# Filler matmuls ahead of four PE phases, and a later slot for the key-norm step in the projection block

A Trainium2 kernel in raw Bass, reviewed for correctness before it was run.

## The reference

~~~python
import numpy as np
import jax
import jax.numpy as jnp
def _softmax(x, axis=-1):
    return jax.nn.softmax(x, axis=axis)
def _gelu(x):
    return jax.nn.gelu(x, approximate=True)
def _silu(x):
    return jax.nn.silu(x)
def _sigmoid(x):
    return jax.nn.sigmoid(x)
def _layernorm(x, axis=-1, eps=1e-05):
    m = jnp.mean(x, axis=axis, keepdims=True)
    v = jnp.var(x, axis=axis, keepdims=True)
    return (x - m) / jnp.sqrt(v + eps)
def _scatter_add(tgt, idx, src, axis=0):
    return tgt.at[idx].add(src)
def _segment_sum(src, seg, n):
    return jax.ops.segment_sum(src, seg, n)
kernel_name = 'mk_vit_tower_d2_tok_img256_r4_9a2f83'
def setup_inputs(seed: int=0):
    np.random.seed(seed)
    _w = jnp.asarray
    def _rec_inputs():
        import jax
        import jax.numpy as jnp
        _rk = jax.random.key(seed)
        x = -7.10856e-05 + 0.999911 * jax.random.normal(jax.random.fold_in(_rk, 1), (4, 64, 128, 64), jnp.float32)
        return x
    x = _rec_inputs()
    def _L0_tok_setup():
        import jax, jax.numpy as jnp
        import numpy as np
        PATCH_LEN = 16
        STRIDE = 8
        PAD = 8
        key = jax.random.key(seed)
        k1, k2 = jax.random.split(key)
        x = jax.random.normal(k1, (32, 64, 128, 64), dtype=jnp.float32)
        in_feat = 64 * (PATCH_LEN // 2 + 1) * 2
        W = jax.random.normal(k2, (64, in_feat), dtype=jnp.float32) * 0.02
        return {'x': x, 'W': W}
    _L0_tok_all = _L0_tok_setup()
    _L0_tok_in = {k: v for k, v in _L0_tok_all.items() if k in ('W',)}
    del _L0_tok_all
    def _L0_attn_setup():
        import jax, jax.numpy as jnp
        import numpy as np
        import math
        B, T, D_MODEL = (1, 512, 64)
        N_Q, N_KV = (16, 1)
        D_HEAD = D_MODEL // N_KV
        QPG = N_Q // N_KV
        ROPE_BASE = 10000.0
        WINDOW = 128
        EPS = 1.1920929e-07
        NEG = -1e+30
        def _rope(x, base=ROPE_BASE):
            t, d = (x.shape[-2], x.shape[-1])
            freqs = base ** (-2.0 * jnp.arange(d // 2, dtype=jnp.float32) / d)
            theta = jnp.arange(t, dtype=jnp.float32)[:, None] * freqs[None, :]
            cos, sin = (jnp.cos(theta), jnp.sin(theta))
            x1, x2 = (x[..., 0::2], x[..., 1::2])
            r1 = x1 * cos - x2 * sin
            r2 = x1 * sin + x2 * cos
            return jnp.stack([r1, r2], axis=-1).reshape(x.shape)
        def _rmsnorm(x, w):
            return x * jax.lax.rsqrt(jnp.mean(x * x, axis=-1, keepdims=True) + EPS) * w
        key = jax.random.key(seed)
        k0, k1, k2, k3 = jax.random.split(key, 4)
        x = jax.random.normal(k0, (B, T, D_MODEL), dtype=jnp.float32)
        wq = jax.random.normal(k1, (QPG * N_KV * D_HEAD, D_MODEL), dtype=jnp.float32) * 0.02
        wkv = jax.random.normal(k2, (2 * D_HEAD * N_KV, D_MODEL), dtype=jnp.float32) * 0.02
        wo = jax.random.normal(k3, (D_MODEL, D_HEAD * N_Q * N_KV), dtype=jnp.float32) * 0.02
        q_norm_w = jnp.ones((D_HEAD,), dtype=jnp.float32)
        k_norm_w = jnp.ones((D_HEAD,), dtype=jnp.float32)
        return {'x': x, 'wq': wq, 'wkv': wkv, 'wo': wo, 'q_norm_w': q_norm_w, 'k_norm_w': k_norm_w}
    _L0_attn_all = _L0_attn_setup()
    _L0_attn_in = {k: v for k, v in _L0_attn_all.items() if k in ('wq', 'wkv', 'wo', 'q_norm_w', 'k_norm_w')}
    del _L0_attn_all
    def _L0_ffn_setup():
        import jax, jax.numpy as jnp
        import numpy as np
        NUM_EXPERTS = 8
        TOP_K = 2
        B, S, D = (8, 2048, 64)
        def _moe(tokens, router_w, w1, b1, w2, b2):
            N = tokens.shape[0]
            E = router_w.shape[0]
            logits = tokens.astype(jnp.float32) @ router_w.astype(jnp.float32).T
            probs = jax.nn.softmax(logits, axis=-1)
            rw, re = jax.lax.top_k(probs, TOP_K)
            if TOP_K > 1:
                rw = rw / jnp.maximum(rw.sum(-1, keepdims=True), 1e-12)
            rw = rw.astype(tokens.dtype)
            combine = jnp.zeros((N, E), tokens.dtype).at[jnp.arange(N)[:, None], re].set(rw)
            out = tokens
            for e in range(E):
                h = jax.nn.gelu(tokens @ w1[e] + b1[e], approximate=False)
                y = h @ w2[e] + b2[e]
                out = out + combine[:, e:e + 1] * y
            return out
        key = jax.random.key(seed)
        ks = jax.random.split(key, 4)
        scale = 1.0 / np.sqrt(D).astype(np.float32)
        return {'input_embeddings': jax.random.normal(ks[0], (B, S, D), jnp.float32), 'router_w': jax.random.normal(ks[1], (NUM_EXPERTS, D), jnp.float32) * scale, 'w1': jax.random.normal(ks[2], (NUM_EXPERTS, D, D), jnp.float32) * scale, 'b1': jnp.zeros((NUM_EXPERTS, D), jnp.float32), 'w2': jax.random.normal(ks[3], (NUM_EXPERTS, D, D), jnp.float32) * scale, 'b2': jnp.zeros((NUM_EXPERTS, D), jnp.float32)}
    _L0_ffn_all = _L0_ffn_setup()
    _L0_ffn_in = {k: v for k, v in _L0_ffn_all.items() if k in ('router_w', 'w1', 'b1', 'w2', 'b2')}
    del _L0_ffn_all
    def _L1_attn_setup():
        import jax, jax.numpy as jnp
        import numpy as np
        BN_EPS = 1e-05
        key = jax.random.key(seed)
        ks = jax.random.split(key, 12)
        B, N, d_e, d_a = (16, 512, 64, 64)
        s_e = 1.0 / np.sqrt(d_e)
        return {'x': jax.random.normal(ks[0], (B, N, d_e), dtype=jnp.float32), 'Wq': jax.random.uniform(ks[1], (d_e, d_a), jnp.float32, -s_e, s_e), 'bq': jax.random.uniform(ks[2], (d_a,), jnp.float32, -s_e, s_e), 'Wk': jax.random.uniform(ks[3], (d_e, d_a), jnp.float32, -s_e, s_e), 'bk': jax.random.uniform(ks[4], (d_a,), jnp.float32, -s_e, s_e), 'Wv': jax.random.uniform(ks[5], (d_e, d_e), jnp.float32, -s_e, s_e), 'bv': jax.random.uniform(ks[6], (d_e,), jnp.float32, -s_e, s_e), 'Wl': jax.random.uniform(ks[7], (d_e, d_e), jnp.float32, -s_e, s_e), 'bl': jax.random.uniform(ks[8], (d_e,), jnp.float32, -s_e, s_e), 'gamma': jnp.ones((d_e,), jnp.float32), 'beta': jnp.zeros((d_e,), jnp.float32)}
    _L1_attn_all = _L1_attn_setup()
    _L1_attn_in = {k: v for k, v in _L1_attn_all.items() if k in ('Wq', 'bq', 'Wk', 'bk', 'Wv', 'bv', 'Wl', 'bl', 'gamma', 'beta')}
    del _L1_attn_all
    def _L1_ffn_setup():
        import math
        import jax, jax.numpy as jnp
        import numpy as np
        CAPACITY_FACTOR = 1.25
        key = jax.random.key(seed)
        ks = jax.random.split(key, 5)
        B, L, D, F, E = (8, 2048, 64, 256, 8)
        h = jax.random.normal(ks[0], (B, L, D), dtype=jnp.float32)
        gate_w = jax.random.normal(ks[1], (D, E), dtype=jnp.float32) * 0.02
        gate_b = jnp.zeros((E,), dtype=jnp.float32)
        w1 = jax.random.normal(ks[2], (E, D, F), dtype=jnp.float32) * (1.0 / math.sqrt(D))
        b1 = jnp.zeros((E, F), dtype=jnp.float32)
        w2 = jax.random.normal(ks[3], (E, F, D), dtype=jnp.float32) * (1.0 / math.sqrt(F))
        b2 = jnp.zeros((E, D), dtype=jnp.float32)
        return {'h': h, 'gate_w': gate_w, 'gate_b': gate_b, 'w1': w1, 'b1': b1, 'w2': w2, 'b2': b2}
    _L1_ffn_all = _L1_ffn_setup()
    _L1_ffn_in = {k: v for k, v in _L1_ffn_all.items() if k in ('gate_w', 'gate_b', 'w1', 'b1', 'w2', 'b2')}
    del _L1_ffn_all
    return {'x': x, 'L0_tok_W': _L0_tok_in['W'], 'L0_attn_wq': _L0_attn_in['wq'], 'L0_attn_wkv': _L0_attn_in['wkv'], 'L0_attn_wo': _L0_attn_in['wo'], 'L0_attn_q_norm_w': _L0_attn_in['q_norm_w'], 'L0_attn_k_norm_w': _L0_attn_in['k_norm_w'], 'L0_ffn_router_w': _L0_ffn_in['router_w'], 'L0_ffn_w1': _L0_ffn_in['w1'], 'L0_ffn_b1': _L0_ffn_in['b1'], 'L0_ffn_w2': _L0_ffn_in['w2'], 'L0_ffn_b2': _L0_ffn_in['b2'], 'L1_attn_Wq': _L1_attn_in['Wq'], 'L1_attn_bq': _L1_attn_in['bq'], 'L1_attn_Wk': _L1_attn_in['Wk'], 'L1_attn_bk': _L1_attn_in['bk'], 'L1_attn_Wv': _L1_attn_in['Wv'], 'L1_attn_bv': _L1_attn_in['bv'], 'L1_attn_Wl': _L1_attn_in['Wl'], 'L1_attn_bl': _L1_attn_in['bl'], 'L1_attn_gamma': _L1_attn_in['gamma'], 'L1_attn_beta': _L1_attn_in['beta'], 'L1_ffn_gate_w': _L1_ffn_in['gate_w'], 'L1_ffn_gate_b': _L1_ffn_in['gate_b'], 'L1_ffn_w1': _L1_ffn_in['w1'], 'L1_ffn_b1': _L1_ffn_in['b1'], 'L1_ffn_w2': _L1_ffn_in['w2'], 'L1_ffn_b2': _L1_ffn_in['b2']}
def reference(x, L0_tok_W, L0_attn_wq, L0_attn_wkv, L0_attn_wo, L0_attn_q_norm_w, L0_attn_k_norm_w, L0_ffn_router_w, L0_ffn_w1, L0_ffn_b1, L0_ffn_w2, L0_ffn_b2, L1_attn_Wq, L1_attn_bq, L1_attn_Wk, L1_attn_bk, L1_attn_Wv, L1_attn_bv, L1_attn_Wl, L1_attn_bl, L1_attn_gamma, L1_attn_beta, L1_ffn_gate_w, L1_ffn_gate_b, L1_ffn_w1, L1_ffn_b1, L1_ffn_w2, L1_ffn_b2):
    import jax
    import jax.numpy as jnp
    def _L0_tok_ref(x, W):
        import jax, jax.numpy as jnp
        import numpy as np
        PATCH_LEN = 16
        STRIDE = 8
        PAD = 8
        B, C, T, V = x.shape
        xp = jnp.pad(x, ((0, 0), (0, 0), (0, PAD), (0, 0)), mode='edge')
        Tp = T + PAD
        N = (Tp - PATCH_LEN) // STRIDE + 1
        idx = jnp.arange(N)[:, None] * STRIDE + jnp.arange(PATCH_LEN)[None, :]
        patches = xp[:, :, idx, :]
        patches = jnp.transpose(patches, (0, 4, 2, 3, 1))
        xf = jnp.fft.rfft(patches, axis=-2, norm='ortho')
        F = xf.shape[-2]
        x_real = xf.real.reshape(B, V, N, F * C)
        x_imag = xf.imag.reshape(B, V, N, F * C)
        x_emb = jnp.concatenate([x_real, x_imag], axis=-1)
        x_emb = x_emb @ W.T
        return x_emb.reshape(B, V * N, -1)
    def _L0_attn_ref(x, wq, wkv, wo, q_norm_w, k_norm_w):
        import jax, jax.numpy as jnp
        import numpy as np
        import math
        B, T, D_MODEL = (1, 512, 64)
        N_Q, N_KV = (16, 1)
        D_HEAD = D_MODEL // N_KV
        QPG = N_Q // N_KV
        ROPE_BASE = 10000.0
        WINDOW = 128
        EPS = 1.1920929e-07
        NEG = -1e+30
        def _rope(x, base=ROPE_BASE):
            t, d = (x.shape[-2], x.shape[-1])
            freqs = base ** (-2.0 * jnp.arange(d // 2, dtype=jnp.float32) / d)
            theta = jnp.arange(t, dtype=jnp.float32)[:, None] * freqs[None, :]
            cos, sin = (jnp.cos(theta), jnp.sin(theta))
            x1, x2 = (x[..., 0::2], x[..., 1::2])
            r1 = x1 * cos - x2 * sin
            r2 = x1 * sin + x2 * cos
            return jnp.stack([r1, r2], axis=-1).reshape(x.shape)
        def _rmsnorm(x, w):
            return x * jax.lax.rsqrt(jnp.mean(x * x, axis=-1, keepdims=True) + EPS) * w
        Bx, Tx, C = x.shape
        q = x @ wq.T
        kv = x @ wkv.T
        k, v = (kv[..., :N_KV * D_HEAD], kv[..., N_KV * D_HEAD:])
        q = q.reshape(Bx, Tx, QPG, N_KV, D_HEAD).transpose(0, 2, 3, 1, 4)
        k = k.reshape(Bx, Tx, 1, N_KV, D_HEAD).transpose(0, 2, 3, 1, 4)
        v = v.reshape(Bx, Tx, 1, N_KV, D_HEAD).transpose(0, 2, 3, 1, 4)
        q = _rmsnorm(_rope(q), q_norm_w)
        k = _rmsnorm(_rope(k), k_norm_w)
        rows = jnp.arange(Tx)[:, None]
        cols = jnp.arange(Tx)[None, :]
        mask = (cols <= rows) & (rows - cols <= WINDOW)
        scale = 1.0 / math.sqrt(D_HEAD)
        scores = jnp.einsum('bqgtd,bqgsd->bqgts', q, k) * scale
        scores = jnp.where(mask[None, None, None], scores, NEG)
        attn = jax.nn.softmax(scores, axis=-1)
        out = jnp.einsum('bqgts,bqgsd->bqgtd', attn, v)
        out = out.transpose(0, 3, 1, 2, 4).reshape(Bx, Tx, QPG * N_KV * D_HEAD)
        return out @ wo.T
    def _L0_ffn_ref(input_embeddings, router_w, w1, b1, w2, b2):
        import jax, jax.numpy as jnp
        import numpy as np
        NUM_EXPERTS = 8
        TOP_K = 2
        B, S, D = (8, 2048, 64)
        def _moe(tokens, router_w, w1, b1, w2, b2):
            N = tokens.shape[0]
            E = router_w.shape[0]
            logits = tokens.astype(jnp.float32) @ router_w.astype(jnp.float32).T
            probs = jax.nn.softmax(logits, axis=-1)
            rw, re = jax.lax.top_k(probs, TOP_K)
            if TOP_K > 1:
                rw = rw / jnp.maximum(rw.sum(-1, keepdims=True), 1e-12)
            rw = rw.astype(tokens.dtype)
            combine = jnp.zeros((N, E), tokens.dtype).at[jnp.arange(N)[:, None], re].set(rw)
            out = tokens
            for e in range(E):
                h = jax.nn.gelu(tokens @ w1[e] + b1[e], approximate=False)
                y = h @ w2[e] + b2[e]
                out = out + combine[:, e:e + 1] * y
            return out
        b, s, d = input_embeddings.shape
        tokens = input_embeddings.reshape(b * s, d)
        return _moe(tokens, router_w, w1, b1, w2, b2).reshape(b, s, d)
    def _L1_attn_ref(x, Wq, bq, Wk, bk, Wv, bv, Wl, bl, gamma, beta):
        import jax, jax.numpy as jnp
        import numpy as np
        BN_EPS = 1e-05
        q = x @ Wq + bq
        k = x @ Wk + bk
        v = x @ Wv + bv
        d_a = q.shape[-1]
        score = jnp.einsum('bnd,bmd->bnm', q, k) / jnp.asarray(d_a, q.dtype)
        score = jax.nn.softmax(score, axis=2)
        attn = jnp.einsum('bnm,bmd->bnd', score, v)
        h = attn @ Wl + bl
        mean = jnp.mean(h, axis=(0, 1))
        var = jnp.mean((h - mean) ** 2, axis=(0, 1))
        y = jax.nn.relu((h - mean) * jax.lax.rsqrt(var + BN_EPS) * gamma + beta)
        return y + x
    def _L1_ffn_ref(h, gate_w, gate_b, w1, b1, w2, b2):
        import math
        import jax, jax.numpy as jnp
        import numpy as np
        CAPACITY_FACTOR = 1.25
        B, L, D = h.shape
        E = gate_w.shape[1]
        T = B * L
        C = max(1, math.ceil(CAPACITY_FACTOR * T / E))
        x = h.reshape(T, D)
        logits = x @ gate_w + gate_b
        probs = jax.nn.softmax(logits, axis=-1)
        idx = jnp.argmax(probs, axis=-1)
        prb = jnp.take_along_axis(probs, idx[:, None], axis=1)[:, 0]
        one_hot = jax.nn.one_hot(idx, E, dtype=jnp.float32)
        pos = (jnp.cumsum(one_hot, axis=0) * one_hot).sum(-1).astype(jnp.int32) - 1
        kept = pos < C
        pos_safe = jnp.where(kept, pos, C)
        buf = jnp.zeros((E, C, D), dtype=h.dtype).at[idx, pos_safe].set(x, mode='drop')
        hmid = jax.nn.relu(jnp.einsum('ecd,edf->ecf', buf, w1) + b1[:, None, :])
        ybuf = jnp.einsum('ecf,efd->ecd', hmid, w2) + b2[:, None, :]
        pos_g = jnp.minimum(pos, C - 1)
        y_tok = ybuf[idx, pos_g] * (prb * kept)[:, None]
        y = y_tok.reshape(B, L, D)
        y = jnp.nan_to_num(y, nan=0.0, posinf=10000.0, neginf=-10000.0)
        return y
    h = _L0_tok_ref(x, L0_tok_W)
    h = h + _L0_attn_ref(_layernorm(h, axis=-1), L0_attn_wq, L0_attn_wkv, L0_attn_wo, L0_attn_q_norm_w, L0_attn_k_norm_w)
    h = h + _L0_ffn_ref(_layernorm(h, axis=-1), L0_ffn_router_w, L0_ffn_w1, L0_ffn_b1, L0_ffn_w2, L0_ffn_b2)
    h = h + _L1_attn_ref(_layernorm(h, axis=-1), L1_attn_Wq, L1_attn_bq, L1_attn_Wk, L1_attn_bk, L1_attn_Wv, L1_attn_bv, L1_attn_Wl, L1_attn_bl, L1_attn_gamma, L1_attn_beta)
    h = h + _L1_ffn_ref(_layernorm(h, axis=-1), L1_ffn_gate_w, L1_ffn_gate_b, L1_ffn_w1, L1_ffn_b1, L1_ffn_w2, L1_ffn_b2)
    return h
_drawn_inputs = setup_inputs
def setup_inputs(seed=0):
    import zlib
    import numpy as np
    out = dict(_drawn_inputs(seed))
    spreads = {'L0_attn_q_norm_w': (1.0, 0.6),
     'L0_attn_k_norm_w': (1.0, 0.6),
     'L0_ffn_b1': (0.0, 0.1),
     'L0_ffn_b2': (0.0, 0.1),
     'L1_attn_gamma': (1.0, 0.2),
     'L1_attn_beta': (0.0, 0.1),
     'L1_ffn_gate_b': (0.0, 0.1),
     'L1_ffn_b1': (0.0, 0.8),
     'L1_ffn_b2': (0.0, 0.8)}
    factors = {'L1_attn_bq': 34.736, 'L1_attn_bk': 64.0, 'L1_attn_bv': 64.0, 'L1_attn_bl': 64.0}
    for name, (base, spread) in spreads.items():
        noise = np.random.default_rng([zlib.crc32(name.encode()), seed]).standard_normal(out[name].shape)
        drawn = base * np.exp(spread * noise) if base else spread * noise
        out[name] = jnp.asarray(drawn.astype(out[name].dtype))
    for name, factor in factors.items():
        out[name] = (out[name] * factor).astype(out[name].dtype)
    return out
~~~

## The kernel before

This version passed the check below.

Parts that the change does not touch are left out, as marked.

~~~python
from contextlib import ExitStack
import numpy as np
import concourse.bass as bass
from concourse import mybir
F32 = mybir.dt.float32
BF16 = mybir.dt.bfloat16
I32 = mybir.dt.int32
U32 = mybir.dt.uint32
ALU = mybir.AluOpType
ACT = mybir.ActivationFunctionType
X = mybir.AxisListType.X
P = 128
IMAGES, CH, T, V = 4, 64, 128, 64
D = 64
PATCH, STRIDE = 16, 8
NPATCH = T // STRIDE
SEQ = V * NPATCH
TILES = SEQ // P
ALLT = IMAGES * TILES
FREQ = PATCH // 2 + 1
HEADS = 16
PAIRS = HEADS // 2
WINDOW = 128
CHUNK = 32
CHUNKS = SEQ // CHUNK
SPAN = WINDOW + CHUNK
EARLY = WINDOW // CHUNK
NQ = 4
E = 8
F1 = 256
FCH = E * F1 // P
GROUP_TILES = 4
GROUPS = ALLT // GROUP_TILES
GT = GROUP_TILES * P
CAPACITY = -(-5 * IMAGES * SEQ // (4 * E))
LN_EPS = 1e-5
BN_EPS = 1e-5
RMS_EPS = 1.1920929e-07
HUGE = 3.4028235e38
HALF = 512
Q_COLS, K_COLS, MOE_COLS, Q1_COLS = 0, 2 * PAIRS * P, 2 * (PAIRS + 1) * P, 2 * (PAIRS + 1) * P + E * D
K1_COLS = Q1_COLS + P
PROJ = K1_COLS + P
FFN_COLS = FCH * P + E
SLOT_TILES = E * CAPACITY // P
HALF_TILES = SLOT_TILES // 2
SLOT_ROWS = CAPACITY // SLOT_TILES
CHUNKS_X = HALF_TILES // 4
PER_EXPERT = CAPACITY // P
class Chain:
    def __init__(self, engine, sem):
        self.engine, self.sem, self.n = engine, sem, 0
    def step(self, ins):
        self.n += 1
        ins.then_inc(self.sem, 1)
        self.engine.wait_ge(self.sem, self.n)
def program(nc, inp, out, sent_rows, answered_rows):
    with ExitStack() as ctx:
        def sb(name, shape, dt=F32):
            return ctx.enter_context(nc.sbuf_tensor(name, shape, dt))
        def sem(name):
            return ctx.enter_context(nc.semaphore(name))
        ps = ctx.enter_context(nc.psum_tensor("ps", [P, 8, HALF], F32))
        bank = [ps[:, i, :] for i in range(8)]
        shapes = {k: (list(v.shape), v.dtype) for k, v in inp.items()}
        loaded = ["ident", "dft", "rope_cos", "rope_sin", "lower", "first_weight",
                  "tok_w", "by_head", "wv0", "wo0", "router", "moe_b1", "moe_w2", "wvT1", "wl1", "proj_w"]
        big1 = sb("big1", [P, PAIRS, SEQ])
        big2 = sb("big2", [P, PAIRS, SEQ])
        early = ("ident", "wvT1", "wl1", "moe_w2")
        aside = ("tok_w", "moe_w2")
        sbuf = {k: sb("s_" + k, *shapes[k]) for k in loaded if k not in aside}
# ... lines 73 to 75 left out
        moe_b2_rows = big2[:, 0, P + E // 2 * D:P + E // 2 * D + E * D]
        proj_w = sbuf["proj_w"]
        moe_w2 = sb("moe_w2", [P, E // 2, D])
        row_of_t_rows = big2[:, 0, 0:P]
        window_mask_rows = big2[:, 1, 0:(EARLY + 1) * SPAN].rearrange("p (v k) -> p v k", k=SPAN)
        row_of_t = sb("row_of_t", [P, P], BF16)
        window_mask = sb("window_mask", [P, EARLY + 1, SPAN], BF16)
        ident, lower = sbuf["ident"], sbuf["lower"]
        qn, kn, wqk = sb("qn", [P, 1]), sb("kn", [P, 1]), sb("wqk", [P, 1])
        bq, bk = sb("bq", [P, 1]), sb("bk", [P, 1])
# ... lines 86 to 117 left out
        st = sb("st", [P, 8, TILES])
        xT = sb("xT", [P, HALF])
        qT = big1[:].rearrange("p a n -> p (a n)").rearrange("p (c a t) -> p c a t", a=PAIRS, t=CHUNK)
        sq = big2[:].rearrange("p a n -> p (a n)").rearrange("p (c a t) -> p c a t", a=PAIRS, t=CHUNK)
        oT = big2
        work = sb("work", [P, 4 * HALF])
        prod = xflat[:, 3 * SEQ:7 * SEQ].rearrange("p (a c n) -> p a c n", a=2, c=2)
        probs = work[:, 0:3 * NQ * SPAN].rearrange("p (a q k) -> p a q k", a=3, q=NQ)
# ... lines 126 to 133 left out
        tmp, moe = vrem[:, 0:TILES, :], vrem[:, TILES:2 * TILES, :]
        turned = sb("turned", [P, 2 * HALF])
        pT = sb("pT", [P, 2, (NQ + 1) * P])
        values = xflat[:, 3 * SEQ // 2:2 * SEQ].rearrange("p (i d) -> p i d", d=D)
        k_turned = xflat[:, 2 * SEQ:3 * SEQ]
        outT = work[:, 2 * HALF:3 * HALF]
        tokensT = turned[:, 0:HALF]
        k_squares = turned[:]
        diag = turned[:]
# ... lines 143 to 159 left out
        S = sems
        late = [k for k in loaded if k not in early and k not in ("tok_w", "dft")]
        LATER = 16 * (len(late) + 5)
# ... lines 163 to 202 left out
        def both_products(banks, cols):
            for w in range(2):
                ins = nc.tensor.matmul(bank[banks + w][:], proj_w[half_rows(w), cols], xT[half_rows(w), :], start=True,
                                       stop=True)
            return ins
        def both_banks(first):
            return ps[:, first:first + 2, :].rearrange("p a n -> p (a n)")
        def turn_normed(pe, at):
            pe.wait_ge(S["xn_ready"], 1)
            for j in range(TILES // 2):
                ins = nc.tensor.transpose(bank[at + j // 2][:, P * (j % 2):P * (j % 2) + P], xn[:, j].rearrange("p w d -> p (w d)"), ident[:])
                if j % 2:
                    ins.then_inc(S["xT_psum"], 1)
        def turned_scalar(a, at):
            a.wait_ge(S["xT_psum"], 1)
            nc.scalar.activation(xT[:, 0:HALF // 2], bank[at][:, 0:HALF // 2], ACT.Copy)
        def turned_vector(v, at):
            v.wait_ge(S["xT_psum"], 2)
            v.tensor_copy(xT[:, HALF // 2:], bank[at + 1][:, 0:HALF // 2])
        def setup(block):
            @block.sync
# ... lines 224 to 252 left out
            def _(v):
# ... lines 254 to 263 left out
                for k in range(3):
                    ins = v.tensor_tensor(part_of[:, k:k + 1], ident[:, k:k + 1], ident[:, D + k:D + k + 1], ALU.add)
                ch.step(ins)
                ch.step(v.tensor_reduce(part_of[:, 3:4], part_of[:, 0:3], X, ALU.add))
                v.tensor_scalar(part_rows[:], zeros[:], part_of[:, 3:4], None, ALU.add)
                room = big2[:, 6:8, :].rearrange("p a n -> p (a n)")
                split_bias(v, ch, moe_b2_rows, moe_b2[:], room[:, 0:E * D // 2].bitcast(BF16),
                           room[:, E * D:E * D + E * D // 2].bitcast(BF16), room[:, 2 * E * D:3 * E * D])
                v.tensor_tensor(both_halves[:], ident[:, 0:D], ident[:, D:P], ALU.add)
                for half in range(2):
                    r = slice(D * half, D * half + CHUNK)
# ... lines 275 to 291 left out
                        ins = nc.tensor.matmul(bank[0][D * j:D * j + D, o * STRIDE:(o + 1) * STRIDE], w[:, o, :],
                                               sbuf["dft"][:, j * STRIDE:(j + 1) * STRIDE], start=True, stop=True)
                ins.then_inc(S["tok_done"], 1)
                pe.wait_ge(S["h_ready"], 1)
                nc.tensor.matmul(bank[1][:, 0:D], bvrep[:], sbuf["wl1"][:], start=True, stop=True)
                for r in range(2):
                    ins = nc.tensor.matmul(bank[1][half_rows(r), D:2 * D], sbuf["wvT1"][:], sbuf["wl1"][:], start=True,
                                           stop=True)
                ins.then_inc(S["proj_done"], 1)
                pe.wait_ge(S["xn_ready"], 1)
                pe.wait_ge(S["x_loaded"], 16)
                for r in range(STRIDE):
                    ins = token_products(r)
                ins.then_inc(S["prod_done"], 1)
            @block.scalar
            def _(a):
                load_x(nc.scalar, 0, S["x_loaded"])
                a.wait_ge(S["prod_done"], 1)
                nc.scalar.activation(tokensT, bank[5][:], ACT.Copy)
        def load_x(sp, b, s):
            sp.dma_start(xb[:], inp["x"][bass.ds(b, 1)].rearrange("b p r s -> (b p) r s")).then_inc(s, 16)
        def token_products(r):
            for w in range(2):
                ins = nc.tensor.matmul(bank[5][D * w:D * w + D, :], weff[:, r, :], xb[:, r, w * HALF:(w + 1) * HALF],
                                       start=(r == 0), stop=(r == STRIDE - 1))
            return ins
        def turn_halves(src, done):
            for j in range(TILES // 2):
                ins = nc.tensor.transpose(bank[3][:, P * j:P * j + P], src[:, P * j:P * j + P], ident[:])
            ins.then_inc(done, 1)
        def tokens(block):
            @block.tensor
            def _(pe):
                turn_halves(tokensT, S["tok_done"])
                turn_normed(pe, 1)
            @block.scalar
            def _(a):
                a.wait_ge(S["tok_done"], 1)
                nc.scalar.activation(h[:].rearrange("p (w j) d -> p j w d", w=2),
                                     bank[3][:].rearrange("p (j w d) -> p j w d", w=2, d=D), ACT.Copy).then_inc(S["h_ready"], 1)
                turned_scalar(a, 1)
            @block.vector
            def _(v):
                ch = Chain(v, S["dve_chain"])
                v.wait_ge(S["h_ready"], 1)
                layernorm(v, ch, h[:], xn_in_order, tmp, moe, st, TILES)
                turned_vector(v, 1)
        PAIR_ORDER = (PAIRS, *range(PAIRS))
        UNITS = 2 * len(PAIR_ORDER)
        K_SUMS, K_VALUES, K_NORMS = 3, 4, 6
        Q_SUMS = (12, 20)
        ROPE = (sbuf["rope_cos"], sbuf["rope_sin"])
        def project(block):
            @block.tensor
            def _(pe):
                def k_sums():
                    pe.wait_ge(S["square_done"], 1)
                    for i in range(TILES):
                        ins = nc.tensor.matmul(bank[7][:, i:i + 1], k_squares[:, P * i:P * i + P],
                                               sbuf["by_head"][:, 0:1], start=True, stop=True)
                    ins.then_inc(S["v_psum"], 1)
                def token_values():
                    pe.wait_ge(S["v_dve"], 1)
                    for j in range(TILES // 2):
                        for w in range(2):
                            ins = nc.tensor.matmul(bank[6 + w][:, D * j:D * j + D], xT[half_rows(w), P * j:P * j + P],
                                                   sbuf["wv0"][half_rows(w), :], start=True, stop=True)
                    ins.then_inc(S["v_psum"], 1)
                def k_norms():
                    pe.wait_ge(S["v_act"], 1)
                    pe.wait_ge(S["k_root"], 1)
                    for w in range(2):
                        ins = nc.tensor.matmul(bank[6 + w][:], ones[:], diag[:, w * HALF:(w + 1) * HALF], start=True,
                                               stop=True)
                    ins.then_inc(S["v_psum"], 1)
                def q_sums(hh):
                    pe.wait_ge(S["square_done"], 5 + 4 * hh)
                    if hh == 0:
                        pe.wait_ge(S["v_dve"], 2)
                    else:
                        pe.wait_ge(S["q_root"], 2 * hh)
                    for w in range(2):
                        for a in range(4):
                            ins = nc.tensor.matmul(bank[6 + w][32 * a:32 * a + 32, :], sbuf["by_head"][:],
# ... lines 376 to 379 left out
                for s in range(Q_SUMS[1] + 1):
                    if s < UNITS:
# ... lines 382 to 386 left out
                        both_products(2 * (s % 3), slice(first, first + P)).then_inc(S["proj_done"], 1)
                    if s == K_SUMS:
                        k_sums()
                    if s == K_VALUES:
                        token_values()
                    if s == K_NORMS:
                        k_norms()
                    if s in Q_SUMS:
                        q_sums(Q_SUMS.index(s))
            @block.scalar
            def _(a):
                for u, pair in enumerate(PAIR_ORDER):
# ... lines 399 to 403 left out
                    else:
                        nc.scalar.activation(k_squares, src, ACT.Square).then_inc(S["square_done"], 1)
                    if 2 * u == K_VALUES:
                        a.wait_ge(S["v_psum"], 2)
                        nc.scalar.activation(values.rearrange("p (w n) d -> p w (n d)", w=2), ps[:, 6:8, 0:HALF // 2],
                                             ACT.Copy).then_inc(S["v_act"], 1)
            @block.sync
# ... lines 411 to 419 left out
                        sp.dma_start(vwin[P - low:P, s::NQ, :], values[0:low, :, :]).then_inc(S["x_loaded"], 16)
                        n += 1
                for s in range(NQ):
                    for q in range(NQ):
                        sp.dma_start(vrem[CHUNK * q:CHUNK * q + CHUNK, s::NQ, :],
                                     values[CHUNK * s:CHUNK * s + CHUNK, :, :]).then_inc(S["x_loaded"], 16)
                        n += 1
                sp.wait_ge(S["x_loaded"], 16 * n)
            @block.vector
            def _(v):
                ch = Chain(v, S["dve_chain"])
                def q_sums(hh):
                    for w in range(2):
                        v.wait_ge(S["ssq_done"], 2 * hh + w + 1)
                        ch.step(v.transpose(sums_turned, bank[6 + w][:]))
                        v.sem_inc(S["q_root"], 1)
                        ch.step(v.tensor_scalar(rq[:, w * CHUNKS // 2:(w + 1) * CHUNKS // 2, :, hh],
                                                sums_turned.rearrange("p (c e) -> p c e", e=32)[:, :, 0:2], D * RMS_EPS,
                                                None, ALU.add))
                v.wait_ge(later_sem, LATER)
                for s in range(UNITS):
                    u, c = divmod(s, 2)
                    v.wait_ge(S["proj_done"], s + 1)
                    if u >= 2:
                        v.wait_ge(S["rot_done"], u - 1)
                    v.tensor_tensor(prod[:, u % 2, c, :], both_banks(2 * (s % 3)), ROPE[c][:],
                                    ALU.mult).then_inc(S["prod_done"], 1)
                    if s == K_SUMS:
                        v.wait_ge(S["v_psum"], 1)
                        ch.step(v.tensor_scalar(rk[:], bank[7][:, 0:TILES], D * RMS_EPS, None, ALU.add))
                        v.sem_inc(S["v_dve"], 1)
                        one_over_root(v, ch, rk[:], rk[:])
                        v.tensor_tensor(diag[:].rearrange("p (i k) -> p i k", k=P), rows(ident[:], TILES), bc(rk[:], P),
                                        ALU.mult).then_inc(S["k_root"], 1)
                    if s == K_NORMS:
                        v.wait_ge(S["v_psum"], 3)
                        v.scalar_tensor_tensor(out=kT[:, WINDOW:], in0=k_turned, scalar=wqk[:, 0:1], in1=both_banks(6),
                                               op0=ALU.mult, op1=ALU.mult).then_inc(S["v_dve"], 1)
                    if s == Q_SUMS[0]:
                        q_sums(0)
                q_sums(1)
                one_over_root(v, ch, rqflat, rqflat)
            @block.gpsimd
            def _(g):
                g.memset(vwin[:, 0:NQ, :], 0.0).then_inc(S["set_ready"], 1)
                for u, pair in enumerate(PAIR_ORDER):
                    g.wait_ge(S["prod_done"], 2 * u + 2)
                    dst, first, second = k_turned, prod[:, u % 2, 0, :], prod[:, u % 2, 1, :]
                    if pair < PAIRS:
                        dst = qT[:, :, pair, :]
                        first, second = (z.rearrange("p (c t) -> p c t", t=CHUNK) for z in (first, second))
                    g.tensor_tensor(dst, first, second, ALU.add).then_inc(S["rot_done"], 1)
        def windowed(block, b):
            @block.sync
            def _(sp):
                load_x(sp, b + 1, S["x_loaded"])
                sp.wait_ge(S["x_loaded"], 16)
            def s_banks(c):
                return slice(2 * (c % 2), 2 * (c % 2) + 2)
            def row_max(c):
                return ps[:, s_banks(c), HALF - 2:HALF]
            @block.tensor
            def _(pe):
                def scores(c):
                    if c >= 2:
                        pe.wait_ge(S["exp_done"], NQ * (c - 1))
                    variant = min(c, EARLY)
                    tiles = [bank[2 * (c % 2) + e][:, 0:2 * SPAN].rearrange("p (h k) -> p h k", h=2) for e in range(2)]
                    for e in range(2):
# ... lines 489 to 503 left out
                def turn(c):
# ... lines 505 to 507 left out
                    for q in range(NQ + 1):
                        for r in range(2):
                            src = probs[half_rows(r), c % 3, q, 0:P] if q < NQ else own[half_rows(r), c % 2, :]
                            ins = nc.tensor.transpose(bank[4 + r][:, D * q:D * q + D], src, ident[half_rows(r), half_rows(r)])
                    ins.then_inc(S["transposed"], 1)
                def values(c):
# ... lines 514 to 537 left out
                for p in range(PAIRS):
                    for w in range(2):
                        ins = nc.tensor.matmul(bank[0][D * w:D * w + D, :], sbuf["wo0"][:, p, :],
                                               oT[:, p, w * HALF:(w + 1) * HALF], start=(p == 0), stop=(p == PAIRS - 1))
                ins.then_inc(S["proj_done"], 1)
                pe.wait_ge(S["x_loaded"], 16)
# ... lines 544 to 635 left out
        def normalize(v, ch):
            for at in of_round:
                ch.step(v.tensor_reduce(sn[0][:, at], res[:, at, :], X, ALU.add))
                ch.step(v.tensor_scalar(sn[1][:, at], sn[0][:, at], 1.0 / D, None, ALU.mult))
                v.tensor_tensor(hl[:, at, :], res[:, at, :], bc(sn[1][:, at], D), ALU.subtract).then_inc(S["high_done"], 1)
            for k, at in enumerate(of_round):
                v.wait_ge(S["rest_done"], k + 1)
                ins = v.tensor_reduce(sn[2][:, at], squared[:, at, :], X, ALU.add)
            ch.step(ins)
            ch.step(v.tensor_scalar(sn[3], sn[2], 1.0 / D, LN_EPS, ALU.mult, ALU.add))
            one_over_root(v, ch, sn[4], sn[3])
            for b in range(IMAGES):
                at = tiles_of(b)
                v.tensor_tensor(normed_in_order[:, b], hl[:, at, :].rearrange("p (w j) d -> p w j d", w=2),
                                bc(sn[4][:, at], D).rearrange("p (w j) d -> p w j d", w=2),
                                ALU.mult).then_inc(S["xn_ready"], 1)
        def add_normed(g):
            g.wait_ge(S["xn_ready"], IMAGES)
            for b in range(IMAGES):
                by_half = res[:, tiles_of(b), :].rearrange("p (w j) d -> p w j d", w=2)
                g.tensor_tensor(by_half, by_half, normed_in_order[:, b], ALU.add).then_inc(S["set_ready"], 1)
        def squares_of(a):
            for k, at in enumerate(of_round):
                a.wait_ge(S["high_done"], k + 1)
                nc.scalar.activation(squared[:, at, :], hl[:, at, :], ACT.Square).then_inc(S["rest_done"], 1)
        def turn_image(pe, b, at):
            pe.wait_ge(S["xn_ready"], b + 1)
            for j in range(TILES // 2):
                ins = nc.tensor.transpose(bank[at][:, P * j:P * j + P], normed_pairs[:, b, j], ident[:])
            ins.then_inc(S["xT_psum"], 1)
        def keep_turned(a, b, at):
            a.wait_ge(S["xT_psum"], b + 1)
            nc.scalar.activation(turned_all[:, b], bank[at][:], ACT.Copy).then_inc(S["xT_act"], 1)
        def image_products(banks, cols, b):
            for w in range(2):
                ins = nc.tensor.matmul(bank[banks + w][:], proj_w[half_rows(w), cols], turned_all[half_rows(w), b],
                                       start=True, stop=True)
            return ins
        def experts(block):
            comb = lg[7]
            @block.tensor
            def _(pe):
                for b in range(IMAGES):
                    turn_image(pe, b, b)
                for b in range(IMAGES):
                    pe.wait_ge(S["xT_act"], b + 1)
                    for j in range(TILES // 2):
                        for w in range(2):
                            col = E * (TILES // 2 * b + j)
                            ins = nc.tensor.matmul(bank[6 + w][:, col:col + E], turned_all[half_rows(w), b, P * j:P * j + P],
                                                   sbuf["router"][half_rows(w), :], start=True, stop=True)
                ins.then_inc(S["tok_done"], 1)
                def hidden(n):
                    b, k = divmod(n, E // 2)
                    if n >= 2:
                        pe.wait_ge(S["exp_done"], n - 2 + 2)
                    image_products(2 * (n % 2), slice(MOE_COLS + P * k, MOE_COLS + P * k + P), b).then_inc(S["proj_done"], 1)
                def outputs(i):
                    b, t = divmod(i, TILES)
                    if i == 0:
                        pe.wait_ge(S["h_ready"], 1)
                    if t == 0:
                        pe.wait_ge(S["exp_done"], 1 + E // 2 * (b + 1))
                    if i >= 2:
                        pe.wait_ge(S["prod_done"], i - 1)
                    at = 4 + 2 * (i % 2)
                    for r in range(2):
                        nc.tensor.matmul(bank[at + r][:, 0:HALF // 2], part_rows[half_rows(r)],
                                         moe_b2[half_rows(r)].rearrange("p (k r d) -> p r k d", r=2, d=D)[:, r],
                                         start=True, stop=True, skip_group_check=True)
                    for k in range(E // 2):
                        for r in range(2):
                            ins = nc.tensor.matmul(bank[at + r][:, D * k:D * k + D],
                                                   hT[half_rows(r), b % 2, k, P * t:P * t + P], moe_w2[half_rows(r), k, :],
                                                   start=False, stop=True, skip_group_check=True)
                    ins.then_inc(S["pv_done"], 1)
                for n in range(2 * (E // 2)):
# ... lines 713 to 733 left out
            def _(v):
# ... lines 735 to 765 left out
                for i in range(ALLT):
# ... lines 767 to 769 left out
                    if i >= 4:
                        v.wait_ge(S["scaled"], i - 3)
                    at = 4 + 2 * (i % 2)
                    gate = comb[:, ALLT // 2 * w + TILES // 2 * b + j, :].rearrange("p (k r) -> p r k", r=2)
                    v.tensor_tensor(yw[:, i % 4].rearrange("p (r k) d -> p r k d", r=2),
                                    ps[:, at:at + 2, 0:HALF // 2].rearrange("p r (k d) -> p r k d", d=D),
                                    gate.unsqueeze(3).to_broadcast([P, 2, E // 2, D]),
                                    ALU.mult).then_inc(S["prod_done"], 1)
# ... lines 778 to 784 left out
                for i in range(ALLT):
                    g.wait_ge(S["prod_done"], i + 1)
                    if i % 2:
                        g.tensor_tensor(quarters_sum[:, :, i // 2, :], yw[:, i % 4, 0:4, :], yw[:, i % 4, 4:8, :],
                                        ALU.add).then_inc(S["scaled"], 1)
                    else:
                        ch.step(g.tensor_tensor(yw[:, i % 4, 0:4, :], yw[:, i % 4, 0:4, :], yw[:, i % 4, 4:8, :], ALU.add))
                        g.tensor_tensor(halves_sum[:, :, i // 2, :], yw[:, i % 4, 0:2, :], yw[:, i % 4, 2:4, :],
                                        ALU.add).then_inc(S["scaled"], 1)
        qT1 = big1_flat[:, 2 * ALLT * D:4 * ALLT * D].rearrange("p (b n) -> p b n", b=IMAGES)
        kT1 = xflat[:, 0:4 * SEQ].rearrange("p (b n) -> p b n", b=IMAGES)
        v1 = xflat[:, 4 * SEQ:6 * SEQ].rearrange("p (i d) -> p i d", d=D)
        p1 = big2[:, 0:2, :]
        pT1 = big2[:, 2:4, :]
        oT1 = big2[:, 4, 0:2 * P].rearrange("p (a q) -> p a q", a=2)
        def of_half(turned_tile, r):
            return turned_tile.rearrange("p (k r t) -> p r k t", r=2, t=D)[:, r]
        def full(block):
            @block.tensor
            def _(pe):
                def projections(b):
                    pe.wait_ge(S["xT_act"], b + 1)
                    if b:
                        pe.wait_ge(S["h_ready"], b)
                        pe.wait_ge(S["square_done"], b)
                        pe.wait_ge(S["v_act"], b)
                    for n, first in enumerate((Q1_COLS, K1_COLS)):
                        image_products(2 * n, slice(first, first + P), b).then_inc(S["proj_done"], 1)
                    for j in range(TILES // 2):
                        for w in range(2):
                            ins = nc.tensor.matmul(bank[4 + w][:, D * j:D * j + D],
                                                   turned_all[half_rows(w), b, P * j:P * j + P],
                                                   wvl[half_rows(w), :], start=True, stop=True)
                    ins.then_inc(S["proj_done"], 1)
                turn_image(pe, 0, 6)
                turn_image(pe, 1, 7)
                for b in range(IMAGES):
                    projections(b)
                    if b + 2 < IMAGES:
                        turn_image(pe, b + 2, 6 + b)
                def scores(i):
                    if i == 0:
                        pe.wait_ge(S["h_ready"], IMAGES)
                        pe.wait_ge(S["square_done"], IMAGES)
                    if i >= 2:
                        pe.wait_ge(S["exp_done"], i - 1)
                    b, t = divmod(i, TILES)
                    for w in range(2):
                        ins = nc.tensor.matmul(bank[2 * (i % 2) + w][:], qT1[half_rows(w), b, P * t:P * t + P],
                                               kT1[half_rows(w), b, w * HALF:(w + 1) * HALF], start=True, stop=True)
                    ins.then_inc(S["scores_done"], 1)
                def turn(i):
                    pe.wait_ge(S["exp_done"], i + 1)
                    if i == 0:
                        pe.wait_ge(S["v_act"], IMAGES)
                    else:
                        pe.wait_ge(S["pT_ready"], i)
                        pe.wait_ge(S["pTr_ready"], i)
                    for k in range(8):
                        for r in range(2):
                            ins = nc.tensor.transpose(bank[4 + r][:, D * k:D * k + D],
                                                      p1[half_rows(r), i % 2, P * k:P * k + P],
                                                      ident[half_rows(r), half_rows(r)])
                    ins.then_inc(S["transposed"], 1)
                def values(i):
                    pe.wait_ge(S["pT_ready"], i + 1)
                    pe.wait_ge(S["pTr_ready"], i + 1)
                    if i >= 1:
                        pe.wait_ge(S["oT_ready"], i)
# ... lines 854 to 874 left out
            def _(a):
# ... lines 876 to 878 left out
                for b in range(IMAGES):
# ... lines 880 to 883 left out
                    nc.scalar.activation(v1[:, tiles_of(b), :].rearrange("p (w j) d -> p w (j d)", w=2),
                                         ps[:, 4:6, 0:HALF // 2], ACT.Copy).then_inc(S["v_act"], 1)
                    if b + 2 < IMAGES:
                        keep_turned(a, b + 2, 6 + b)
# ... lines 888 to 972 left out
                v.memset(ten_k[:, 1, :], -1e4)
                v.wait_ge(S["proj_done"], 2)
                ch.step(v.tensor_reduce(var_row[:], bank[1][:].rearrange("p (i d) -> p d i", d=D), X, ALU.add))
                ch.step(v.tensor_scalar(var_row[:], var_row[:], BN_EPS, None, ALU.add))
                one_over_root(v, ch, mean_row[:], var_row[:])
                ch.step(v.tensor_copy(var_row[:], mean_row[:]))
                ch.step(v.tensor_tensor(var_row[:], var_row[:], gammarow[:], ALU.mult))
                ch.step(v.tensor_tensor(hl[:], hl[:], rows(var_row[:], ALLT), ALU.mult))
                ch.step(v.tensor_tensor(hl[:], hl[:], rows(betarow[:], ALLT), ALU.add))
                ch.step(v.scalar_tensor_tensor(out=res[:], in0=hl[:], scalar=0.0, in1=res[:], op0=ALU.max, op1=ALU.add))
        G = GROUP_TILES
        xn_all = big1_flat[:, 0:ALLT * D].rearrange("p (i d) -> p i d", d=D)
        xn_turned = big1_flat[:, ALLT * D:2 * ALLT * D].rearrange("p (j n) -> p j n", n=P)
        came = big1_flat[:, 2 * ALLT * D:2 * ALLT * D + SLOT_TILES * D].rearrange("p (t n) -> p t n", n=2 * D)
        fetched = xn_all
        came_turned = big2_flat[:, 0:HALF_TILES * P].rearrange("p (t n) -> p t n", n=P)
        squares = big2_flat[:, HALF_TILES * P:HALF_TILES * P + ALLT * D].rearrange("p (i d) -> p i d", d=D)
        answers = big2_flat[:, HALF_TILES * P:HALF_TILES * P + SLOT_TILES * D].rearrange(
            "p (e j d) -> p e j d", e=E, d=D)
        hid_at = HALF_TILES * P + SLOT_TILES * D
        hid = big2_flat[:, hid_at:hid_at + 4 * CAPACITY].rearrange("p (b f n) -> p b f n", b=2, f=2)
        y_gated, y_finite = (vwin[:].rearrange("p c d -> p (c d)")[:, G * D * k:G * D * (k + 1)] for k in range(2))
        maski = vwin[:].rearrange("p c d -> p (c d)")[:, 2 * G * D:3 * G * D].bitcast(I32)
        y_out = vrem[:].rearrange("p (g i) d -> p g (i d)", i=G)
        sa = [st_all[:, k, :] for k in range(8)]
        PAIR_TILES = ALLT // 2
        COLS = 2 * E
        def in_order(e, f):
            return hid[:, e % 2, f, :].rearrange("p (t a s) -> p a t s", a=2, s=SLOT_ROWS)
        def both(n):
            return ps[:, 2 * (n % 3):2 * (n % 3) + 2, 0:CAPACITY // 2].rearrange("p a (t s) -> p a t s", s=SLOT_ROWS)
        def routed(block):
            @block.tensor
            def _(pe):
                for j in range(PAIR_TILES):
                    if j % 4 == 0:
                        pe.wait_ge(S["xn_ready"], j // 4 + 1)
                    ins = nc.tensor.transpose(bank[j // 4][:, P * (j % 4):P * (j % 4) + P],
                                              xn_all[:, 2 * j:2 * j + 2, :].rearrange("p a d -> p (a d)"), ident[:])
                    if j % 4 == 3:
                        ins.then_inc(S["xT_psum"], 1)
                for j in range(PAIR_TILES):
                    if j % 4 == 0:
                        pe.wait_ge(S["xT_act"], j // 4 + 1)
                    for a in range(2):
                        r = slice(D * a, D * a + D)
                        ins = nc.tensor.matmul(bank[6 + a][:, E * j:E * j + E], xn_turned[r, j, :],
                                               ffn_w[r, FCH * P:FFN_COLS], start=True, stop=True)
                ins.then_inc(S["tok_done"], 1)
                pe.wait_ge(S["bias_ready"], 1)
                chosen = la[4].rearrange("p i e -> p (i e)")
                nc.tensor.matmul(bank[5][:, 0:ALLT * E], lower[:], chosen, start=True, stop=True)
                nc.tensor.matmul(bank[5][:, ALLT * E:2 * ALLT * E], ones[:], chosen, start=True,
                                 stop=True).then_inc(S["ssq_done"], 1)
                for t in range(HALF_TILES):
                    if t % 4 == 0:
                        pe.wait_ge(S[f"back{t // 4}"], 16)
                    ins = nc.tensor.transpose(bank[t // 4][:, P * (t % 4):P * (t % 4) + P], came[:, t, :], ident[:])
                    if t % 4 == 3:
                        ins.then_inc(S["turned_back"], 1)
                def hidden(n):
                    e, f = divmod(n, 2)
                    if n < 3:
                        pe.wait_ge(S["xT_dve"], (HALF_TILES // 4) // 2)
                        pe.wait_ge(S["low_done"], HALF_TILES // 4 - (HALF_TILES // 4) // 2)
                    else:
                        pe.wait_ge(S["hid_dve" if (n - 3) % 2 else "hid_act"], (n - 3) // 2 + 1)
                    for a in range(2):
                        r = slice(D * a, D * a + D)
# ... lines 1042 to 1080 left out
            def _(v):
# ... lines 1082 to 1160 left out
                for gg in range(GROUPS):
                    v.wait_ge(S[f"got{gg}"], 16 * G)
                    at = slice(gg * G, gg * G + G)
                    ch.step(v.tensor_tensor(y_gated.rearrange("p (i d) -> p i d", d=D), fetched[:, at, :],
                                            bc(gates[:, at], D), ALU.mult))
                    v.memset(y_finite, 0.0)
                    ch.step(v.tensor_tensor(maski, y_gated, y_gated, ALU.is_equal))
# ... lines 1168 to 1171 left out
                    ch.step(v.copy_predicated(y_finite, maski, ten_k[:, 1, :]))
                    v.tensor_tensor(y_out[:, gg, :], y_finite, res[:, at, :].rearrange("p i d -> p (i d)"),
                                    ALU.add).then_inc(S["last"], 1)
            @block.gpsimd
# ... lines 1176 to 1210 left out
def constants():
    f = np.float32
    c = {"ident": np.eye(P, dtype=f), "lower": np.triu(np.ones((P, P), f))}
    k, n = np.arange(FREQ)[:, None], np.arange(PATCH)[None, :]
    ang = 2 * np.pi * k * n / PATCH
# ... lines 1216 to 1219 left out
    c["rope_cos"] = np.tile(np.cos(theta), (2, 1)).astype(f)
    c["rope_sin"] = np.tile(np.sin(theta) * sign, (2, 1)).astype(f)
    t = np.arange(CHUNK)
    c["row_of_t"] = np.tile(np.eye(CHUNK, dtype=f), (1, NQ))
# ... lines 1224 to 1231 left out
    c["first_weight"] = np.tile(np.arange(E, 0, -1, dtype=f), (P, 1))
    return c
def layouts(i):
# ... lines 1235 to 1245 left out
    return {
# ... lines 1247 to 1252 left out
        "router": two(a["L0_ffn_router_w"].T),
        "proj_w": two(np.concatenate([q, k, w1.transpose(2, 0, 1, 3).reshape(D, E * D), *[a["L1_attn_Wq"]] * 2,
                                      *[a["L1_attn_Wk"]] * 2], axis=1)),
        "moe_b1": a["L0_ffn_b1"].reshape(E // 2, P).T,
# ... lines 1257 to 1268 left out
def kernel(**inputs):
# ... lines 1270 to 1273 left out
    for name, a in {**constants(), **layouts(inputs)}.items():
        a = np.ascontiguousarray(a)
        arrays[f"in_{name}"] = a
        args[name] = nc.dram_tensor(f"in_{name}", a.shape, mybir.dt.from_np(a.dtype), kind="ExternalInput").ap()
    out = nc.dram_tensor("out", (IMAGES * SEQ, D), F32, kind="ExternalOutput").ap()
    sent = nc.dram_tensor("sent_rows", (E * CAPACITY + IMAGES * SEQ, D), F32, kind="Internal").ap()
    answered = nc.dram_tensor("answered_rows", (E * CAPACITY, D), F32, kind="Internal").ap()
# ... lines 1281 to 1284 left out
~~~

## The change

The change keeps TensorE busy while it would otherwise wait for a layernorm, so that its clock gate is already open when the real transposes and products begin. A helper, `idle_products`, issues full-width matmuls of `ident` against the first 512 columns of `proj_w` into a PSUM bank that is free at that moment; it is called in `tokens`, `experts`, `full` and `routed`. In `project`, the key-norm broadcast moves from step 6 to step 8 on TensorE, and VectorE consumes it at step 9, so neither engine stalls on the other.

~~~diff
--- before.py
+++ after.py
@@ -32,8 +32,9 @@
 GROUP_TILES = 4
 GROUPS = ALLT // GROUP_TILES
 GT = GROUP_TILES * P
 CAPACITY = -(-5 * IMAGES * SEQ // (4 * E))
+IDLE_PRODUCTS = 11
 LN_EPS = 1e-5
 BN_EPS = 1e-5
 RMS_EPS = 1.1920929e-07
 HUGE = 3.4028235e38
@@ -322,8 +323,9 @@
         def tokens(block):
             @block.tensor
             def _(pe):
                 turn_halves(tokensT, S["tok_done"])
+                idle_products(5, 6)
                 turn_normed(pe, 1)
             @block.scalar
             def _(a):
                 a.wait_ge(S["tok_done"], 1)
@@ -337,9 +339,9 @@
                 layernorm(v, ch, h[:], xn_in_order, tmp, moe, st, TILES)
                 turned_vector(v, 1)
         PAIR_ORDER = (PAIRS, *range(PAIRS))
         UNITS = 2 * len(PAIR_ORDER)
-        K_SUMS, K_VALUES, K_NORMS = 3, 4, 6
+        K_SUMS, K_VALUES, K_NORMS, K_SCALED = 3, 4, 8, 9
         Q_SUMS = (12, 20)
         ROPE = (sbuf["rope_cos"], sbuf["rope_sin"])
         def project(block):
             @block.tensor
@@ -450,9 +452,9 @@
                         v.sem_inc(S["v_dve"], 1)
                         one_over_root(v, ch, rk[:], rk[:])
                         v.tensor_tensor(diag[:].rearrange("p (i k) -> p i k", k=P), rows(ident[:], TILES), bc(rk[:], P),
                                         ALU.mult).then_inc(S["k_root"], 1)
-                    if s == K_NORMS:
+                    if s == K_SCALED:
                         v.wait_ge(S["v_psum"], 3)
                         v.scalar_tensor_tensor(out=kT[:, WINDOW:], in0=k_turned, scalar=wqk[:, 0:1], in1=both_banks(6),
                                                op0=ALU.mult, op1=ALU.mult).then_inc(S["v_dve"], 1)
                     if s == Q_SUMS[0]:
@@ -670,12 +672,16 @@
             for w in range(2):
                 ins = nc.tensor.matmul(bank[banks + w][:], proj_w[half_rows(w), cols], turned_all[half_rows(w), b],
                                        start=True, stop=True)
             return ins
+        def idle_products(at, n=IDLE_PRODUCTS):
+            for _ in range(n):
+                nc.tensor.matmul(bank[at][:], ident[:], proj_w[:, 0:HALF], start=True, stop=True)
         def experts(block):
             comb = lg[7]
             @block.tensor
             def _(pe):
+                idle_products(7)
                 for b in range(IMAGES):
                     turn_image(pe, b, b)
                 for b in range(IMAGES):
                     pe.wait_ge(S["xT_act"], b + 1)
@@ -815,8 +821,9 @@
                             ins = nc.tensor.matmul(bank[4 + w][:, D * j:D * j + D],
                                                    turned_all[half_rows(w), b, P * j:P * j + P],
                                                    wvl[half_rows(w), :], start=True, stop=True)
                     ins.then_inc(S["proj_done"], 1)
+                idle_products(5)
                 turn_image(pe, 0, 6)
                 turn_image(pe, 1, 7)
                 for b in range(IMAGES):
                     projections(b)
@@ -1003,8 +1010,9 @@
             return ps[:, 2 * (n % 3):2 * (n % 3) + 2, 0:CAPACITY // 2].rearrange("p a (t s) -> p a t s", s=SLOT_ROWS)
         def routed(block):
             @block.tensor
             def _(pe):
+                idle_products(5)
                 for j in range(PAIR_TILES):
                     if j % 4 == 0:
                         pe.wait_ge(S["xn_ready"], j // 4 + 1)
                     ins = nc.tensor.transpose(bank[j // 4][:, P * (j % 4):P * (j % 4) + P],
~~~

## The check

The check is the build for the chip, then a run in the instruction-level simulator with its race detector on. The run must end, and the outputs must be finite and agree with the reference within bounds. The ways it can end:

A. it passes
B. a data race: two accesses to the same memory (SBUF, PSUM or DRAM) that nothing orders, a PSUM bank conflict among them
C. a semaphore race: a wait that different increments can meet, or an increment or clear that is not ordered with a wait and can change what the wait sees
D. deadlock or hang: instructions wait on each other for ever, whether the build finds the cycle, the simulator stops, or the run times out
E. NaN or inf turns up in an output or on the way
F. wrong values: finite, but they differ from the reference by more than the check allows
G. a read of memory that was never written or still holds another tile's data, or an access out of bounds
H. the build refuses the kernel: no space, an operand or instruction that the hardware rules do not allow, or a check of the builder such as low-precision accumulation
I. the chip stops the program with an error

## The review, before the run

**Filler operands: the place that deserves the least trust.** `nc.tensor.matmul(bank[at][:], ident[:], proj_w[:, 0:HALF], ...)` carries no wait.
- `ident` is in `early` and is already used in `setup`, so it is safe.
- `proj_w` is not in `early`. It falls into `late = [k for k in loaded if k not in early and k not in ("tok_w", "dft")]`, whose loads count towards `LATER = 16 * (len(late) + 5)` on `later_sem`.
- The only visible wait for that count is `v.wait_ge(later_sem, LATER)` in `project`, and it is on VectorE.
- `later_sem` is kept apart from the `S[...]` semaphores, whose counts restart in each block. That fits loads meant to stay in flight past the end of `setup`.
- Before the change, TensorE first touched `proj_w` in `both_products`, inside `project`. Now `idle_products(5, 6)` reads it one block earlier, in `tokens`.
- The whole `tokens` block is shown, and no engine in it waits for `later_sem`. On the first image the six fillers follow `turn_halves` directly.

Block ends order the engines, but this SP DMA is known to be complete only when its semaphore is waited on; the code itself writes waits such as `sp.wait_ge(S["x_loaded"], 16 * n)` for that purpose. Unless an omitted line of `setup` waits for the late loads, the DMA write of `proj_w` and this PE read are unordered. Such a wait would make VectorE's wait in `project` redundant.

The result lands in bank 5 and is overwritten later, so values would not suffer; the race detector would still object. `setup` contains the image load and 16 full-width products, so the bytes have probably landed by then.

**Second doubt on the same operand.** `ffn_w` is 2056 columns wide and its declaration is not shown. If it reuses the spent Q/K columns of `proj_w` (2304 wide) and is loaded during `experts` or `full`, fillers there would also meet a DMA write. This is unproved.

**Filler destinations.**
- `tokens`, bank 5: the block's real work uses bank 3 and banks 1 and 2. The earlier ScalarE read of bank 5 into `tokensT` belongs to the previous block. Safe.
- `experts`, bank 7: the image transposes use banks 0 to 3, and router logits reach bank 7 later from TensorE in program order with `start=True`. Safe.
- `full`, bank 5: the first transposes use 6 and 7. Values go to 4 and 5 afterwards, and ScalarE reads them after `proj_done`. Safe.
- `routed`, bank 5: transposes use 0 to 3, logits 6 and 7, and the `lower` product overwrites bank 5 later. Safe.
- No filler increments a semaphore, so no count shifts.

**Key-norm move, with counts.**
- TensorE `k_sums` at step 3 and `token_values` at step 4 bring `v_psum` to 2; `k_norms` at step 8 brings it to 3.
- `k_norms` waits for `v_act` 1 (ScalarE at `2 * u == K_VALUES`) and `k_root` 1 (VectorE at step 3). Both are produced without needing step 8.
- VectorE at step 9 waits for `v_psum` 3. TensorE issues `k_norms` before the step 9 product, so there is no cycle.
- `v_dve` reaches 2 at VectorE step 9; `q_sums(0)` waits for it at step 12 before rewriting banks 6 and 7.
- `diag` shares `turned` with `k_squares`. The squares are consumed before `v_psum` 1, and no visible writer touches `turned` between steps 3 and 9.
- `k_turned` lies at 2·SEQ to 3·SEQ and `prod` starts at 3·SEQ, so later rotations leave it intact. `rot_done` has already been waited on.

**Shapes and build.** `proj_w` has 2304 + 512 + 128 + 128 = 3072 columns. The 512-column fp32 output fills exactly one bank. `idle_products` is defined after `tokens` but is looked up only when the block functions are called. No accumulation group is open at any filler.

**Numerics.** No used result changes.

Chances: A 24%, B 61%, C 2%, D 2%, E 4%, F 1%, G 5%, H 1%, I 0%.
Forecast: B

## The result

The version failed with a data race.

~~~text
RaceCondition: Single-core race (core 0)
READ(s_proj_w) without proper synchronization with prior op WRITE(s_proj_w) that updates later_loaded to 160, but this READ only waited on later_loaded >= 0. The prior op is SDMA packets on HWDGE queue of SP (qSPDynamicHW) engines 0,1,2,3,4,5,6,7,8,9,10,11,12,13,14,15 (#28 on engine 0).
Prior Instruction I-80 :  SP DMACopy out=[dt.float32@s_proj_w_set:[[3072, 128], [1, 3072]]] in=[dt.float32@in_proj_w_set:[[3072, 128], [1, 3072]]] queue=qSPDynamicHW mode=Copy oob_is_err=True cce_op=AluOpType.bypass single_packet=False ant_dge_precooked=True  update:S[later_loaded]+=16
Current Instruction I-346 :  PE Matmult out=[dt.float32@ps_set+2560:[[4096, 128], [1, 512]]] in=[dt.float32@s_proj_w_set:[[3072, 128], [1, 512]], dt.float32@s_ident_set:[[128, 128], [1, 128]]] start_tensor_calc=True stop_tensor_calc=True tile_size=(128, 128) tile_position=(0, 0) 
~~~

## The repair

A later version passed the same check. Against the failing version:

~~~diff
--- before.py
+++ after.py
@@ -318,19 +318,19 @@
             return ins
         def turn_halves(src, done):
             for j in range(TILES // 2):
                 ins = nc.tensor.transpose(bank[3][:, P * j:P * j + P], src[:, P * j:P * j + P], ident[:])
             ins.then_inc(done, 1)
         def tokens(block):
             @block.tensor
             def _(pe):
                 turn_halves(tokensT, S["tok_done"])
-                idle_products(5, 6)
+                idle_products(5, 6, xflat[:, 0:HALF])
                 turn_normed(pe, 1)
             @block.scalar
             def _(a):
                 a.wait_ge(S["tok_done"], 1)
                 nc.scalar.activation(h[:].rearrange("p (w j) d -> p j w d", w=2),
                                      bank[3][:].rearrange("p (j w d) -> p j w d", w=2, d=D), ACT.Copy).then_inc(S["h_ready"], 1)
                 turned_scalar(a, 1)
             @block.vector
             def _(v):
@@ -667,21 +667,21 @@
             ins.then_inc(S["xT_psum"], 1)
         def keep_turned(a, b, at):
             a.wait_ge(S["xT_psum"], b + 1)
             nc.scalar.activation(turned_all[:, b], bank[at][:], ACT.Copy).then_inc(S["xT_act"], 1)
         def image_products(banks, cols, b):
             for w in range(2):
                 ins = nc.tensor.matmul(bank[banks + w][:], proj_w[half_rows(w), cols], turned_all[half_rows(w), b],
                                        start=True, stop=True)
             return ins
-        def idle_products(at, n=IDLE_PRODUCTS):
+        def idle_products(at, n=IDLE_PRODUCTS, moved=proj_w[:, 0:HALF]):
             for _ in range(n):
-                nc.tensor.matmul(bank[at][:], ident[:], proj_w[:, 0:HALF], start=True, stop=True)
+                nc.tensor.matmul(bank[at][:], ident[:], moved, start=True, stop=True)
         def experts(block):
             comb = lg[7]
             @block.tensor
             def _(pe):
                 idle_products(7)
                 for b in range(IMAGES):
                     turn_image(pe, b, b)
                 for b in range(IMAGES):
                     pe.wait_ge(S["xT_act"], b + 1)
~~~

## Which parts matter

Each of these was run through the same check:

- only the part of the repair at lines 676 to 678 (from `def idle_products(at, n=IDLE_PRODUCTS):`) of the failing version: failed with a data race, as before

## Why

**The fault.** `idle_products` reads `proj_w[:, 0:HALF]` on TensorE. The call `idle_products(5, 6)` in `tokens` runs it before anything visible has waited for that weight's load.

The load is a late one. `loaded` has 16 names. Taking out the four in `early`, `tok_w` and `dft` leaves ten, with `proj_w` last. `LATER = 16 * (len(late) + 5)` is therefore 240. If the ten are issued in list order, the tenth brings the count to 160, and the message gives that figure: `updates later_loaded to 160`. The issuing loop is left out.

The visible wait on this semaphore is `v.wait_ge(later_sem, LATER)` on VectorE in `project`, the block after `tokens`. In the version before, the first visible TensorE read of `proj_w` was `both_products` in `project`. The change moved that read one block earlier without any ordering.

**Reading the message.** I-80 is SP's copy into `s_proj_w_set`. I-346 is a TensorE matmul with `s_ident_set` as one operand and 512 columns of `s_proj_w_set` as the other. It writes `ps_set+2560`, and 2560 / 512 is bank 5.

`tokens`, `full` and `routed` all fill bank 5. The read `only waited on later_loaded >= 0`, so no wait on the load reached it. That fits `tokens`, the one filler call that precedes the wait in `project`. The passing version, which changes the operand of that call alone, confirms this.

**The repair.** It has two parts.
- The new parameter `moved=proj_w[:, 0:HALF]` changes nothing by itself, because the default is the old operand. Run alone it failed with a data race, as before.
- The call `idle_products(5, 6, xflat[:, 0:HALF])` removes the fault. It depends on the new parameter, so the two are needed together. The call alone was not run.

The definition of `xflat` is left out; the name and its uses suggest a flat view of the image buffer `xb`. If so, for the first image TensorE has itself waited, with `pe.wait_ge(S["x_loaded"], 16)` in `setup`, before `token_products` reads `xb`. The load has therefore landed before the filler reads it. The wait of the same form in `windowed` plausibly covers later images, though the lines after it are left out.

This is a cure and not a silencing: the unordered access no longer exists. No visible line uses the filler's result, so the choice of operand should not affect any output. A `pe.wait_ge(later_sem, LATER)` ahead of the fillers would also order the read, but TensorE would have to wait for the weights (not run).

**What has nothing to do with it.** The fillers in `experts`, `full` and `routed` still read `proj_w` in the passing version. They come after `project`, so the wait there and the block ends put the load before them. The move of `K_NORMS` to 8 and the new `K_SCALED` at 9 are also unchanged in the passing version.

**Not settled.** The message does not say whether the bytes had landed when TensorE read them. It reports missing ordering only.

## On a chip

Probably only the checker objects. By the skill page "DMA: Bandwidth & Descriptors", data is known to have landed only once the full semaphore count has arrived, so the filler could read stale or partly written weights; but by the code, no visible line reads its bank 5 result before matmuls with `start=True` overwrite it. That no other harm follows rests on nothing shown.

## The review in hindsight

The review forecast B and named the operand, the block and the missing wait. The step that decided it was sorting `proj_w` into `late`, finding that the only visible wait on `later_sem` is VectorE's in `project`, and then seeing that "Now `idle_products(5, 6)` reads it one block earlier, in `tokens`."

It also weighed the left-out lines of `setup` sensibly: a wait there "would make VectorE's wait in `project` redundant". It kept the end of a block, which orders engines, apart from the completion of a DMA.

The "Second doubt", that `ffn_w` might reuse columns of `proj_w`, was marked unproved. The passing version keeps those three fillers on `proj_w`, so the check found no such conflict. The remark that the bytes "have probably landed by then" was inferred from the work in `setup`, and no timing is shown that settles it either way; the forecast did not need it.

Its findings that the other fillers' banks and the counts of the key-norm move were safe agree with the passing version, which leaves both as they were.

## What to carry to other kernels

A filler or warm-up instruction is a real read, even when its result is thrown away. For each operand, find the DMA that loads it and the wait on that DMA's semaphore, and check that the wait is ordered before the new reader and not merely before the first old one. When a helper is called from several phases, check each call by itself, the earliest first. Data that the same engine has already waited for is a good candidate to feed a filler; check also that nothing can be rewriting that data, or using the destination bank, while the filler runs.
